# A change to a kernel

A Trainium2 kernel in Tile. Each change is traced through the code before it is run; then its result is given, and at the end why.

## The inputs

The reference program's inputs, by name, type and shape:

~~~text
L0_attn_x: float32 [8, 256, 128]
L0_attn_in_w: float32 [256, 128]
L0_attn_in_b: float32 [256]
L0_attn_conv_w: float32 [256, 1, 4]
L0_attn_conv_b: float32 [256]
L0_attn_xp_w: float32 [32, 256]
L0_attn_xp_b: float32 [32]
L0_attn_out_w: float32 [128, 16]
L0_attn_out_b: float32 [128]
L0_ffn_w1_w: float32 [512, 128]
L0_ffn_w1_s: float32 [512]
L0_ffn_w2_w: float32 [512, 128]
L0_ffn_w2_s: float32 [512]
L0_ffn_h1_w: float32 [512, 512]
L0_ffn_h1_s: float32 [512]
L0_ffn_h2_w: float32 [512, 512]
L0_ffn_h2_s: float32 [512]
L0_ffn_w3_w: float32 [128, 512]
L0_ffn_w3_s: float32 [128]
L1_attn_wq: float32 [128, 1024]
L1_attn_wk: float32 [128, 1024]
L1_attn_wv: float32 [128, 1024]
L1_attn_wo: float32 [1024, 128]
L1_attn_W1: float32 [16, 64, 64]
L1_attn_b1: float32 [16, 1, 64]
L1_attn_theta: float32 [16, 64, 1]
L1_attn_theta_bias: float32 [16, 1, 1]
L1_attn_alpha: float32 [64]
L1_attn_gamma: float32 [16, 1, 64]
L1_attn_beta: float32 [16, 1, 64]
L1_ffn_gate_w: float32 [8, 128]
L1_ffn_gate_b: float32 [8]
L1_ffn_w1: float32 [8, 128, 512]
L1_ffn_b1: float32 [8, 512]
L1_ffn_w2: float32 [8, 512, 128]
L1_ffn_b2: float32 [8, 128]
L1_ffn_sw1: float32 [128, 512]
L1_ffn_sb1: float32 [512]
L1_ffn_sw2: float32 [512, 128]
L1_ffn_sb2: float32 [128]
~~~

## The kernel

This version passes the check below. Parts that the changes do not touch are left out, as marked.

~~~python
from contextlib import ExitStack
import numpy as np
import concourse.bacc as bacc
import concourse.bass as bass
import concourse.tile as tile
from concourse import mybir
from concourse._compat import with_exitstack
from concourse.bass_utils import run_bass_kernel_spmd
from concourse.masks import make_identity
F32 = mybir.dt.float32
AF = mybir.ActivationFunctionType
ALU = mybir.AluOpType
AX = mybir.AxisListType
P = 128
B, S, D = 8, 256, 128
NS = 16
DI = 256
FF = 512
H, HD, K = 16, 64, 64
HH = H // 2
NCH = S // K
NBP = B // 2
HC = H * HD
E = 8
NE = E + 1
TB = NBP * P
NT = NCH * NBP
NJ = 2 * B * S // P + E - 1
GJ = 3
NG = NJ // GJ
CAP = B * S
NXG = E * CAP + (NJ - 2 * B * S // P) * P
SLOTS = (0, 2, 3, 5, 1, 4)
EARLY, ROUTE = 8, 5
FFN = ((0, 8), (1, 8), (2, 8), (3, 8), (4, 2))
SHARED = ((4, 4), (5, 4), (14, 2), (15, 4), (16, 2))
ROUTED = ((6, 4), (7, 6), (8, 6), (9, 6), (10, 6), (11, 6), (12, 6))
FETCHES = ((13, 8), (14, 8), (15, 8), (16, 8))
C_EW2, C_EB1, C_EB2 = FF, 2 * FF, 2 * FF + 4
NEW = C_EB2 + D
I32 = mybir.dt.int32
C_INB, C_CW, C_CB = 0, 2, 10
C_W1S, C_W2S, C_H1S, C_H2S = 12, 16, 20, 24
C_ALPHA, C_INVK = 28, 29
NCOL = C_INVK + 1
R_XPB, R_OUTB, R_GB = 0, 32, 160
NRA = 184
R_B1, R_BE = 0, HC
R_G, R_TH = 0, HC
@with_exitstack
def tile_two_layers(ctx: ExitStack, tc: tile.TileContext, t: dict, out: bass.AP):
    nc = tc.nc
    const = ctx.enter_context(tc.tile_pool(name="const", bufs=1))
    small = ctx.enter_context(tc.tile_pool(name="small", bufs=2))
    ps1 = ctx.enter_context(tc.tile_pool(name="ps1", bufs=4, space=bass.MemoryType.PSUM))
    ps2 = ctx.enter_context(tc.tile_pool(name="ps2", bufs=2, space=bass.MemoryType.PSUM))
    side = {}
    side_ctx = ExitStack()
    side["ffn"] = side_ctx.enter_context(tc.tile_pool(name="ffn", bufs=1, side="right"))
    def bank(name):
        return ps1.tile([P, 512], F32, tag="bank", name=name)
    def two_banks(name):
        return ps2.tile([P, 2, 512], F32, tag="two", name=name)
    def resident(name, shape):
        return const.tile(shape, F32, tag=name, name=name)
    def resident_i(name, shape):
        return const.tile(shape, I32, tag=name, name=name)
    def load(name, shape, pool=const):
        sb = pool.tile(shape, F32, tag=name, name=name)
        nc.sync.dma_start(out=sb, in_=t[name])
        return sb
    ident = resident("ident", [P, P])
    make_identity(nc, ident)
    neg_half = resident("neg_half", [P, H])
    nc.gpsimd.memset(neg_half, -0.5)
    block_ones = resident("block_ones", [P, P])
    nc.gpsimd.memset(block_ones, 0.0)
    nc.gpsimd.memset(block_ones[0:64, 0:64], 1.0)
    nc.gpsimd.memset(block_ones[64:128, 64:128], 1.0)
    earlier = resident("earlier", [P, P])
    nc.gpsimd.memset(earlier, 1.0)
    nc.gpsimd.affine_select(
        out=earlier, in_=earlier, compare_op=ALU.is_gt, fill=0.0, base=0, pattern=[[1, P]],
        channel_multiplier=-1,
    )
    all_ones = resident("all_ones", [P, P])
    nc.gpsimd.memset(all_ones, 1.0)
    restart = resident("restart", [P, E, NBP])
    nc.gpsimd.memset(restart, 1.0)
    nc.gpsimd.memset(restart[:, :, 0:1], 0.0)
    rank = resident("rank", [P, E])
    room = resident("room", [P, E])
    free = resident("free", [P, E])
    for e in range(E):
        nc.gpsimd.memset(rank[:, e : e + 1], float(E - e))
        nc.gpsimd.memset(room[:, e : e + 1], float(e * CAP))
        nc.gpsimd.memset(free[:, e : e + 1], float(e * CAP))
    x1 = [resident(f"x1_{n}", [P, NBP, D]) for n in range(NCH)]
    xnT = [resident(f"xnT_{n}", [P, NBP, P]) for n in range(NCH)]
    xg_dram = tc.dram_tile([NXG, D], F32, name="xg_dram")
    yg_dram = tc.dram_tile([NJ * P, D], F32, name="yg_dram")
    turn = []
    def transfer(**what):
        ins = nc.gpsimd.indirect_dma_start(**what).ins
        tc.add_manual_dep(
            ins, turn[0].name,
            mybir.DependencyInfo(mybir.DependencyClass.NoSync, mybir.DependencyReason.DATA),
            reason="in turn",
        )
        return ins
    def rsqrt(dst, src, scale, eps, width):
        v = small.tile([P, H], F32, tag="rs_v", name="rs_v")
        nc.gpsimd.tensor_scalar(v[:, :width], src, scale, eps, ALU.mult, ALU.add)
        turn[:] = [nc.gpsimd.tensor_tensor(dst, v[:, :width], neg_half[:, :width], ALU.pow).ins]
    pending = []
    def later(f):
        pending.append(f)
    def flush():
        now, pending[:] = pending[:], []
        for f in now:
            f()
    def flush_all():
        while pending:
            flush()
    def ln_stats(src):
        st = small.tile([P, NBP, 6], F32, tag="ln_st", name="ln_st")
        mv = small.tile([P, NBP, 2], F32, tag="ln_mv", name="ln_mv")
        for i in range(NBP):
            nc.vector.bn_stats(st[:, i, :], src[:, i, :])
            nc.vector.bn_aggr(mv[:, i, :], st[:, i, :])
        rstd = small.tile([P, NBP], F32, tag="ln_r", name="ln_r")
        rsqrt(rstd, mv[:, :, 1], 1.0, 1e-5, NBP)
        return mv, rstd
    def ln_apply_T(src, stats, xn, dstT):
        mv, rstd = stats
        pt = bank("ln_pt").rearrange("p (i q) -> p i q", i=NBP)
        for i in range(NBP):
            nc.vector.tensor_scalar(
                xn[:, i, :], src[:, i, :], mv[:, i, 0:1], rstd[:, i : i + 1], ALU.subtract, ALU.mult
            )
            nc.tensor.transpose(pt[:, i, :], xn[:, i, :], ident)
        nc.scalar.copy(dstT, pt)
    ffn = side["ffn"]
    nc.sync.dma_start(out=x1[0], in_=t["x"][0])
    cols = load("cols", [P, NCOL])
    w1 = load("w1", [P, FF], ffn)
    w2 = load("w2", [P, FF], ffn)
    rows_a = resident("rows_a", [P, NRA])
    nc.sync.dma_start(out=rows_a, in_=t["rows_a"].partition_broadcast(P))
    slot = resident_i("slot", [P, NT, 2])
    slot_f = resident("slot_f", [P, NT, 2])
    wgt = resident("wgt", [P, NT, 2])
    eta = resident("eta", [P, NCH, NBP, H])
    te = resident("te", [P, 1])
    kc = resident("kc", [P, D])
    gw = resident("gw", [P, E + H])
    ready = []
    def scatter(tt, k, rows):
        ins = transfer(
            out=xg_dram,
            out_offset=bass.IndirectOffsetOnAxis(ap=slot[:, tt, k : k + 1], axis=0),
            in_=rows,
            in_offset=None,
        )
        tc.declare_no_dep(ins, group="scatter", reason="distinct rows")
        tc.add_to_no_dep_group("scatter", ins)
    def ffn_steps(n):
        s = {}
        def first(m):
            if m == 0:
                s["g"] = ffn.tile([P, 4, TB], F32, tag="g", name="g", bufs=2)
            ms = slice(m * P, (m + 1) * P)
            p1 = bank("p1")
            nc.tensor.matmul(p1, lhsT=w1[:, ms], rhs=xnT[n], start=True, stop=True)
            p2 = bank("p2")
            nc.tensor.matmul(p2, lhsT=w2[:, ms], rhs=xnT[n], start=True, stop=True)
            gs = ffn.tile([P, TB], F32, tag="gs", name="gs", bufs=2)
            nc.scalar.activation(gs, p1, AF.Silu, scale=cols[:, C_W1S + m : C_W1S + m + 1])
            later(
                lambda: nc.vector.scalar_tensor_tensor(
                    s["g"][:, m, :], p2, cols[:, C_W2S + m : C_W2S + m + 1], gs, ALU.mult, ALU.mult
                )
            )
        def hidden(w, c, src, dst, m):
            if m == 0:
                s[dst] = ffn.tile([P, 4, TB], F32, tag="g", name=dst, bufs=2)
            pm = bank("pm")
            for k in range(4):
                nc.tensor.matmul(
                    pm, lhsT=w[:, k, m * P : (m + 1) * P], rhs=s[src][:, k, :],
                    start=(k == 0), stop=(k == 3),
                )
            nc.scalar.activation(s[dst][:, m, :], pm, AF.Gelu, scale=cols[:, c + m : c + m + 1])
        def mix(half):
            if half == 0:
                s["po"] = bank("po0")
                nc.tensor.matmul(
                    s["po"], lhsT=ysp[:, n].rearrange("p x k -> p (x k)"),
                    rhs=out_w.rearrange("p b d -> p (b d)"), start=True, stop=False,
                )
            for bp in (2 * half, 2 * half + 1):
                for k in range(4):
                    nc.tensor.matmul(
                        s["po"][:, bp * D : (bp + 1) * D], lhsT=s["g2"][:, k, bp * P : (bp + 1) * P],
                        rhs=w3[:, k, :], start=False, stop=(bp == NBP - 1 and k == 3),
                    )
            if half == 1:
                later(residual)
        def residual():
            nc.vector.tensor_tensor(
                x1[n], x1[n], s["po"].rearrange("p (b d) -> p b d", b=NBP), ALU.add
            )
            s["stats"] = ln_stats(x1[n])
            later(norm)
        def norm():
            s["xn"] = const.tile([P, NBP, D], F32, tag="xn1", name="xn1")
            ln_apply_T(x1[n], s["stats"], s["xn"], xnT[n])
            nc.gpsimd.tensor_tensor(x1[n], x1[n], kc[:, None, :].to_broadcast([P, NBP, D]), ALU.add)
            later(gates)
        def gates():
            s["pg"] = bank("pg")[:, : NBP * (E + H)].rearrange("p (b c) -> p b c", b=NBP)
            for bp in range(NBP):
                nc.tensor.matmul(s["pg"][:, bp, :], lhsT=xnT[n][:, bp, :], rhs=gw, start=True, stop=True)
            later(scores)
        def scores():
            sg = small.tile([P, NBP, E + H], F32, tag="sg", name="sg")
            nc.vector.tensor_tensor(
                sg, s["pg"], rows_a[:, None, R_GB : R_GB + E + H].to_broadcast([P, NBP, E + H]), ALU.add
            )
            nc.scalar.activation(sg, sg, AF.Sigmoid)
            later(lambda: rates(sg))
        def rates(sg):
            nc.vector.tensor_scalar(eta[:, n], sg[:, :, E : E + H], te, None, ALU.mult)
            s["s"] = sg[:, :, 0:E]
            work = const.tile([P, 7, NBP * E], F32, tag="rt", name="rt")
            s["w"] = [work[:, i, :] for i in range(7)]
            choose(0)
            later(lambda: choose(1))
        def t_e(ap):
            return ap.rearrange("p (t e) -> p t e", e=E)
        def e_t(ap):
            return ap.rearrange("p (e t) -> p e t", e=E)
        mine = slice(n * NBP, (n + 1) * NBP)
        def choose(k):
            shape = [P, NBP, E]
            left = t_e(s["w"][2]) if k else s["s"]
            m = wgt[:, mine, k]
            nc.vector.tensor_reduce(m, left, AX.X, ALU.max)
            eq = t_e(s["w"][k])
            nc.vector.tensor_tensor(eq, left, m.unsqueeze(2).to_broadcast(shape), ALU.is_equal)
            nc.vector.tensor_tensor(eq, eq, rank[:, None, :].to_broadcast(shape), ALU.mult)
            mr = small.tile([P, NBP], F32, tag="tk_mr", name="tk_mr")
            nc.vector.tensor_reduce(mr, eq, AX.X, ALU.max)
            nc.vector.tensor_tensor(eq, eq, mr.unsqueeze(2).to_broadcast(shape), ALU.is_equal)
            if k == 0:
                nc.vector.scalar_tensor_tensor(t_e(s["w"][2]), eq, -4.0, s["s"], ALU.mult, ALU.add)
            else:
                sel = s["w"][3]
                nc.vector.tensor_tensor(sel, s["w"][0], s["w"][1], ALU.add)
                s["pn"] = bank("pn")[:, : 2 * NBP * E].rearrange("p (a c) -> p a c", a=2)
                nc.tensor.matmul(s["pn"][:, 0, :], lhsT=all_ones, rhs=sel, start=True, stop=True)
                nc.tensor.matmul(s["pn"][:, 1, :], lhsT=earlier, rhs=sel, start=True, stop=True)
                later(find_slots)
        def find_slots():
# ... lines 265 to 288 left out
    with tc.tile_pool(name="l0", bufs=1) as l0, tc.tile_pool(name="l0b", bufs=2) as l0b:
# ... lines 290 to 293 left out
        xp_w = l0.tile([P, 2, 2 * NS + 1], F32, tag="xp_w", name="xp_w")
# ... lines 295 to 299 left out
        rows_g = l0.tile([P, 2 * HC], F32, tag="rows_g", name="rows_g")
        nc.sync.dma_start(out=rows_g, in_=t["rows_g"].partition_broadcast(P))
        w3 = load("w3", [P, 4, D], ffn)
        w3s = l0.tile([P, D], F32, tag="w3s", name="w3s")
        nc.sync.dma_start(out=w3s, in_=t["w3s"].partition_broadcast(P))
        out_w = ffn.tile([P, NBP, D], F32, tag="out_w", name="out_w")
# ... lines 306 to 310 left out
        wv = load("wv", [P, HC])
        rows_b = resident("rows_b", [P, 2 * HC])
        nc.sync.dma_start(out=rows_b, in_=t["rows_b"].partition_broadcast(P))
        W0 = load("W1", [P, HH, HD])
# ... lines 315 to 320 left out
        zeros = l0.tile([P, D], F32, tag="zeros", name="zeros")
# ... lines 322 to 326 left out
        def layernorm0(n):
            xn = l0b.tile([P, NBP, D], F32, tag="ln_xn", name="ln_xn")
            ln_apply_T(x1[n], ln_stats(x1[n]), xn, xnT[n])
            nc.gpsimd.tensor_tensor(
                x1[n], x1[n], rows_a[:, None, R_OUTB : R_OUTB + D].to_broadcast([P, NBP, D]), ALU.add
            )
# ... lines 333 to 340 left out
        for half in range(2):
            hp = l0b.tile([P, B, S + 3], F32, tag="hp", name="hp")
# ... lines 343 to 354 left out
            hc = l0.tile([P, B, S], F32, tag=f"hc_{half}", name=f"hc_{half}")
# ... lines 356 to 372 left out
        abT = l0.tile([P, 2, 2, P], F32, tag="abT", name="abT")
        for j in range(2):
# ... lines 375 to 381 left out
            xp = l0b.tile([P, B, 2 * NS], F32, tag="xp", name="xp")
# ... lines 383 to 386 left out
            ab = l0b.tile([P, 2, 2, NBP, NS], F32, tag="ab", name="ab")
            by_parity = "p (bp par) s -> p par bp s"
            ea = l0b.tile([P, B, NS], F32, tag="ea", name="ea")
# ... lines 390 to 399 left out
        ys = l0.tile([P, S], F32, tag="ys", name="ys")
# ... lines 401 to 404 left out
        ysp = ffn.tile([P, NCH, 2, K], F32, tag="ysp", name="ysp")
# ... lines 406 to 419 left out
        beta = rows_b[:, R_BE : R_BE + HC].rearrange("p (h d) -> p h d", h=H)
# ... lines 421 to 426 left out
        for src, groups in ((W0, HH), (B0, H)):
            m = small.tile([P, H], F32, tag="cmean", name="cmean")[:, :groups]
# ... lines 429 to 434 left out
        for hp in range(HH):
# ... lines 436 to 440 left out
        bpad = l0.tile([P, HH, P], F32, tag="bpad", name="bpad")
        nc.gpsimd.tensor_copy(bpad, headT[:, 1, :].unsqueeze(2).to_broadcast([P, HH, P]))
        pf2 = bank("pf2")[:, 0:D]
        for hp in range(HH):
# ... lines 445 to 459 left out
    l1 = ctx.enter_context(tc.tile_pool(name="l1", bufs=1, reuse_waits="tile"))
    l1b = ctx.enter_context(tc.tile_pool(name="l1b", bufs=2, reuse_waits="tile"))
    def open_moe():
        side_ctx.close()
        side["moe"] = ctx.enter_context(tc.tile_pool(name="moe", bufs=2, side="right", reuse_waits="tile"))
    wrow = resident_i("wrow", [P, NJ])
    xrow = resident_i("xrow", [P, NJ])
    yslot = resident_i("yslot", [P, NT, 2])
    def routing_steps():
        r = {}
        def work(name):
            return side["moe"].tile([P, NEW], F32, tag="ew", name=name, bufs=4)
# ... lines 472 to 480 left out
            r["tiles"] = w[:, 100 : 100 + E]
# ... lines 482 to 487 left out
            n_tiles, last, past = r["tiles"], r["last"], r["past"]
# ... lines 489 to 493 left out
            nc.vector.tensor_reduce(n_tiles, r["full"], AX.X, ALU.add)
# ... lines 495 to 503 left out
        def rows():
            past, first, row = r["past"], r["first"], r["row"]
            nc.vector.tensor_tensor(
                past, past, r["tiles"][:, None, :].to_broadcast([P, NJ, E]), ALU.mult
            )
            nc.vector.tensor_reduce(first, past, AX.X, ALU.add)
            nc.vector.tensor_tensor(first, r["count"], first, ALU.subtract)
            nc.vector.tensor_scalar(first, first, float(P), None, ALU.mult)
            nc.vector.scalar_tensor_tensor(first, row, float(CAP // P), first, ALU.mult, ALU.add)
            nc.vector.tensor_copy(xrow, first)
        def results():
            step = r["last"][:, 0 : E - 1]
            nc.vector.tensor_scalar(step, r["tiles"][:, 0 : E - 1], float(P), -float(CAP), ALU.mult, ALU.add)
# ... lines 517 to 529 left out
        def weights():
            tot = small.tile([P, NT], F32, tag="tk_tot", name="tk_tot")
            nc.vector.tensor_tensor(tot, wgt[:, :, 0], wgt[:, :, 1], ALU.add)
            nc.vector.tensor_scalar(tot, tot, 1e-6, None, ALU.add)
            nc.vector.reciprocal(tot, tot)
            nc.vector.tensor_tensor(wgt, wgt, tot.unsqueeze(2).to_broadcast([P, NT, 2]), ALU.mult)
        return [constants, tiles, rows, results, weights]
    def shared_steps(n, half):
        held = {}
        pairs = slice(2 * half, 2 * half + 2)
        def first():
            held["hid"] = side["moe"].tile([P, 4, 2 * P], F32, tag="hid", name="hid", bufs=1)
            for i in range(2):
                pm = bank("pm1").rearrange("p (m q) -> p m q", m=2)
                for j in range(2):
                    m = 2 * i + j
                    nc.tensor.matmul(
                        pm[:, j, :], lhsT=shared_w[:, m * P : (m + 1) * P], rhs=xnT[n][:, pairs, :],
                        start=True, stop=True,
                    )
                for j in range(2):
                    m = 2 * i + j
                    nc.scalar.activation(
                        held["hid"][:, m, :], pm[:, j, :], AF.Gelu,
                        bias=shared_w[:, C_EB1 + m : C_EB1 + m + 1],
                    )
        def second():
            py = bank("py")[:, : 2 * D]
            for i in range(2):
                for m in range(4):
                    nc.tensor.matmul(
                        py[:, i * D : (i + 1) * D], lhsT=held["hid"][:, m, i * P : (i + 1) * P],
                        rhs=shared_w[:, C_EW2 + m * D : C_EW2 + (m + 1) * D],
                        start=(m == 0), stop=(m == 3),
                    )
            x = x1[n][:, pairs, :]
            nc.vector.scalar_tensor_tensor(
                x, py.rearrange("p (b d) -> p b d", b=2), 0.1, x, ALU.mult, ALU.add
            )
        return [first, second]
    ew, xg, xgT, hidden, ysum, unsummed, unstored = {}, {}, {}, {}, {}, [], []
    def expert_weights(j):
        if j < NJ:
            w = side["moe"].tile([P, NEW], F32, tag="ew", name=f"ew_{j}", bufs=4)
            r = nc.sync.value_load(wrow[0:1, j : j + 1], min_val=0, max_val=E * P)
            nc.sync.dma_start(out=w, in_=t["moe_w"][bass.ds(r, P), :])
            ew[j] = w
    def routed_tokens(g):
        if g < NG:
            xg[g] = side["moe"].tile([P, GJ, D], F32, tag="xg", name="xg", bufs=3)
            for i in range(GJ):
                j = g * GJ + i
                r = nc.sync.value_load(xrow[0:1, j : j + 1], min_val=0, max_val=NXG - P)
                nc.sync.dma_start(out=xg[g][:, i, :], in_=xg_dram[bass.ds(r, P), :])
    def routed_tokens_T(g):
        if g < NG:
            pt = bank("pxg")[:, : GJ * P].rearrange("p (j q) -> p j q", j=GJ)
            src = xg.pop(g)
            for j in range(GJ):
                nc.tensor.transpose(pt[:, j, :], src[:, j, :], ident)
            xgT[g] = side["moe"].tile([P, GJ, P], F32, tag="xgT", name="xgT")
            nc.vector.tensor_copy(xgT[g], pt)
    def routed_first(j):
        w = ew[j]
        ph = bank("phd")
        hid = side["moe"].tile([P, 4, P], F32, tag="rhid", name="rhid")
        for m in range(4):
            ms = slice(m * P, (m + 1) * P)
            nc.tensor.matmul(
                ph[:, ms], lhsT=w[:, ms], rhs=xgT[j // GJ][:, j % GJ, :], start=True, stop=True
            )
        for m in range(4):
            ms = slice(m * P, (m + 1) * P)
            nc.scalar.activation(
                hid[:, m, :], ph[:, ms], AF.Gelu, bias=w[:, C_EB1 + m : C_EB1 + m + 1]
            )
        hidden[j] = hid
    def routed_second(j):
        w = ew[j]
        hid = hidden.pop(j)
        py = bank("pyr")[:, :D]
        for m in range(4):
            nc.tensor.matmul(
                py, lhsT=hid[:, m, :], rhs=w[:, C_EW2 + m * D : C_EW2 + (m + 1) * D],
                start=(m == 0), stop=(m == 3),
            )
        unsummed.append((j, py))
    def routed_sums():
        for j, py in unsummed:
            g, i = divmod(j, GJ)
            if i == 0:
                ysum[g] = side["moe"].tile([P, GJ, D], F32, tag="ys", name="ys")
            nc.vector.tensor_tensor(ysum[g][:, i, :], py, ew.pop(j)[:, C_EB2:NEW], ALU.add)
            if i == GJ - 1:
                unstored.append(g)
        unsummed.clear()
    def store_results():
        while unstored:
            g = unstored.pop()
            nc.sync.dma_start(
                out=yg_dram[g * GJ * P : (g + 1) * GJ * P, :].rearrange("(j p) d -> p j d", p=P),
                in_=ysum.pop(g),
            )
    def load_first_tiles():
        routed_tokens(0)
        for j in range(3):
            expert_weights(j)
        routed_tokens(1)
    def routed_step(j):
        if j == 0:
            routed_tokens_T(0)
            routed_first(0)
        if j % GJ == 0:
            routed_tokens(j // GJ + 2)
        store_results()
        routed_sums()
        expert_weights(j + 3)
        if j % GJ == 1:
            routed_tokens_T(j // GJ + 1)
        if j + 1 < NJ:
            routed_first(j + 1)
        if j < NJ:
            routed_second(j)
        if j == NJ:
            store_results()
    fetched = []
    def fetch(tt, k):
        y = side["moe"].tile([P, D], F32, tag="yc", name="yc", bufs=6)
        transfer(
            out=y, out_offset=None, in_=yg_dram,
            in_offset=bass.IndirectOffsetOnAxis(ap=yslot[:, tt, k : k + 1], axis=0),
        )
        fetched.append((tt, k, y))
    def add_fetched(keep):
        while len(fetched) > keep:
            tt, k, y = fetched.pop(0)
            n, bp = divmod(tt, NBP)
            nc.vector.scalar_tensor_tensor(
                x1[n][:, bp, :], y, wgt[:, tt, k : k + 1], x1[n][:, bp, :], ALU.mult, ALU.add
            )
    Wst = [l1.tile([P, 2, HH, HD], F32, tag=f"W_{bp}", name=f"W_{bp}") for bp in range(NBP)]
    Bst = [l1.tile([P, H, HD], F32, tag=f"B_{bp}", name=f"B_{bp}") for bp in range(NBP)]
    def heads(ap):
        return ap.rearrange("p (h d) -> p h d", h=H)
    def full(ap):
        return ap.rearrange("p a b -> p (a b)")
    def project(xT, w, name):
        pp = two_banks(name)
        for j in range(2):
            nc.tensor.matmul(pp[:, j, :], lhsT=xT, rhs=w[:, j * 512 : (j + 1) * 512], start=True, stop=True)
        return heads(full(pp))
    def transpose_pairs(src, name, bufs=2):
        pt = full(two_banks(f"p{name}")).rearrange("p (h q) -> p h q", h=HH)
        for hp in range(HH):
            nc.tensor.transpose(
                pt[:, hp, :], src[:, 2 * hp : 2 * hp + 2, :].rearrange("p a c -> p (a c)"), ident
            )
        dst = l1b.tile([P, HH, P], F32, tag=name, name=name, bufs=bufs)
        nc.scalar.copy(dst, pt)
        return dst
    queries = {}
    def query_pairs(c, h0):
        if c not in queries:
            queries[c] = l1b.tile([P, HH, 2 * P], F32, tag="xqT", name="xqT")
        n, half = divmod(c, 2)
        pq = full(two_banks("pq")).rearrange("p (h q) -> p h q", q=2 * P)
        for i in range(HH // 2):
            nc.tensor.matmul(
                pq[:, i, :], lhsT=wq[:, (h0 + i) * P : (h0 + i + 1) * P],
                rhs=xnT[n][:, 2 * half : 2 * half + 2, :], start=True, stop=True,
            )
        nc.scalar.copy(queries[c][:, h0 : h0 + HH // 2, :], pq)
    def apply_W(xT, t0, W, name):
        pz = two_banks(name)
        z4 = pz.rearrange("p a (h d) -> p a h d", h=HH)
        for hp in range(HH):
            for b in range(2):
                for a in range(2):
                    ra, rb = slice(a * 64, a * 64 + 64), slice(b * 64, b * 64 + 64)
                    nc.tensor.matmul(
                        z4[rb, a, hp, :], lhsT=xT[ra, hp, t0 + b * 64 : t0 + b * 64 + 64],
                        rhs=W[ra, hp, :] if W is W0 else W[ra, b, hp, :], start=True, stop=True,
                    )
        return z4
    def add_bias(dst, z4, bias):
        by_pair = "p (h a) d -> p h a d"
        nc.vector.tensor_tensor(
            dst.rearrange(by_pair, a=2), z4.rearrange("p a h d -> p h a d"),
            bias.rearrange(by_pair, a=2), ALU.add,
        )
    def per_head(ap):
        return ap.unsqueeze(2).to_broadcast([P, H, HD])
    def square(z):
        sq = l1b.tile([P, H, HD], F32, tag="scr", name="sq")
        nc.scalar.activation(sq, z, AF.Square)
        return sq
    def inverse_std(sq):
        v = small.tile([P, H], F32, tag="var", name="var")
        nc.vector.tensor_reduce(v, sq, AX.X, ALU.add)
        r = small.tile([P, H], F32, tag="rstd", name="rstd")
        rsqrt(r, v, 1.0 / HD, 1e-6, H)
        return r
    class Unit:
        def __init__(self, u):
            self.u = u
            self.n, self.bp = divmod(u, NBP)
        def old(self):
            return (W0, B0) if self.n == 0 else (Wst[self.bp], Bst[self.bp])
        def keys(self):
            self.xk = l1b.tile([P, H, HD], F32, tag="xk", name="xk", bufs=3)
            nc.scalar.copy(self.xk, project(xnT[self.n][:, self.bp, :], wk, "pk"))
        def keys_T(self):
            self.xkT = transpose_pairs(self.xk, "xkT", bufs=1)
        def queries(self):
            query_pairs(self.u // 2, HH // 2 * (self.u % 2))
        def target(self):
            self.t = l1b.tile([P, H, HD], F32, tag="u", name="u", bufs=1)
            nc.vector.tensor_tensor(
                self.t, beta, project(xnT[self.n][:, self.bp, :], wv, "pv"), ALU.subtract
            )
        def apply_keys(self):
            self.z4 = apply_W(self.xkT, 0, self.old()[0], "pz")
        def states(self):
            self.xh = l1b.tile([P, H, HD], F32, tag="xh", name="xh")
            add_bias(self.xh, self.z4, self.old()[1])
            self.sq = square(self.xh)
        def states_std(self):
            self.r = inverse_std(self.sq)
        def normalise(self):
            nc.vector.tensor_tensor(self.xh, self.xh, per_head(self.r), ALU.mult)
            self.er = small.tile([P, H], F32, tag="er", name="er")
            nc.vector.tensor_tensor(self.er, self.r, eta[:, self.n, self.bp, :], ALU.mult)
            self.g = l1b.tile([P, H, HD], F32, tag="gx", name="gx")
            nc.gpsimd.tensor_tensor(self.g, self.xh, gam2, ALU.mult)
            turn[:] = [nc.gpsimd.tensor_tensor(self.g, self.g, self.t, ALU.add).ins]
        def means(self):
            self.s1 = small.tile([P, H], F32, tag="s1", name="s1")
            nc.vector.tensor_reduce(self.s1, self.g, AX.X, ALU.add)
            scr = l1b.tile([P, H, HD], F32, tag="scr", name="scr")
            nc.vector.tensor_tensor(scr, self.g, self.xh, ALU.mult)
            self.s2 = small.tile([P, H], F32, tag="s2", name="s2")
            nc.vector.tensor_reduce(self.s2, scr, AX.X, ALU.add)
            nc.vector.tensor_scalar(self.s1, self.s1, 1.0 / HD, None, ALU.mult)
            nc.vector.tensor_scalar(self.s2, self.s2, 1.0 / HD, None, ALU.mult)
        def gradient(self):
            nc.vector.tensor_tensor(self.xh, self.xh, per_head(self.s2), ALU.mult)
            nc.vector.tensor_tensor(self.g, self.g, self.xh, ALU.subtract)
            nc.vector.tensor_tensor(self.g, self.g, per_head(self.s1), ALU.subtract)
            nc.vector.tensor_tensor(self.g, self.g, per_head(self.er), ALU.mult)
        def steps_of_W(self):
            g = self.g
            self.pw = two_banks("pw")
            w4 = self.pw.rearrange("p b (h d) -> p b h d", h=HH)
            for hp in range(HH):
                for a in range(2):
                    for b in range(2):
                        ra, rb = slice(a * 64, a * 64 + 64), slice(b * 64, b * 64 + 64)
                        nc.tensor.matmul(
                            w4[ra, b, hp, :], lhsT=self.xk[rb, 2 * hp + a, :], rhs=g[rb, 2 * hp + a, :],
                            start=True, stop=True,
                        )
            self.w4 = w4
            self.pb = two_banks("pb")
            for j in range(2):
                nc.tensor.matmul(
                    self.pb[:, j, :], lhsT=block_ones, rhs=full(g[:, j * HH : (j + 1) * HH, :]),
                    start=True, stop=True,
                )
        def update(self):
            W, b = self.old()
            if self.n == 0:
                W = W0[:, None].to_broadcast([P, 2, HH, HD])
            nc.vector.tensor_tensor(Wst[self.bp], W, self.w4, ALU.subtract)
            nc.vector.tensor_tensor(Bst[self.bp], b, heads(full(self.pb)), ALU.subtract)
        def apply_queries(self):
            self.z4 = apply_W(queries[self.u // 2], self.u % 2 * P, Wst[self.bp], "pzq")
        def outputs(self):
            self.o = l1b.tile([P, H, HD], F32, tag="o", name="o", bufs=1)
            add_bias(self.o, self.z4, Bst[self.bp])
            self.sq = square(self.o)
        def outputs_std(self):
            self.r = inverse_std(self.sq)
        def normalise_outputs(self):
            nc.vector.tensor_tensor(self.o, self.o, per_head(self.r), ALU.mult)
        def outputs_T(self):
            self.oT = transpose_pairs(self.o, "oT", bufs=1)
        def mix_heads(self):
            self.po = bank("po1")[:, :D]
            for hp in range(HH):
                nc.tensor.matmul(
                    self.po, lhsT=self.oT[:, hp, :], rhs=wo[:, hp, :], start=(hp == 0), stop=False
                )
            nc.tensor.matmul(
                self.po, lhsT=xnT[self.n][:, self.bp, :], rhs=wqo, start=False, stop=True
            )
        def residual(self):
            x = x1[self.n][:, self.bp, :]
            nc.vector.tensor_tensor(x, x, self.po, ALU.add)
    units = NCH * NBP
    fill = {u: [] for u in range(units + 2)}
    moves = {u: [] for u in range(units + 2)}
    steps = ffn1[EARLY:] + ffn_steps(2) + ffn_steps(3)
    for turn_u, k in FFN:
        fill[turn_u] += [steps.pop(0) for _ in range(k)]
    fill[ROUTE - 1] += [open_moe]
    route = routing_steps()
    shared = [step for n in range(NCH) for half in range(2) for step in shared_steps(n, half)]
    for turn_u, k in SHARED:
        fill[turn_u] += [shared.pop(0) for _ in range(k)]
    fill[ROUTE] += route
    routed = [lambda j=j: routed_step(j) for j in range(NJ + 1)]
    for turn_u, k in ROUTED:
        fill[turn_u] += [routed.pop(0) for _ in range(k)]
    fetches = [lambda tt=tt, k=k: fetch(tt, k) for tt in range(NT) for k in range(2)]
    for turn_u, k in FETCHES:
        moves[turn_u] += [fetches.pop(0) for _ in range(k)]
    ctx.enter_context(tc.manual_schedule(engines={mybir.EngineType.DVE}))
    live = {0: Unit(0)}
    live[0].keys()
    live[0].keys_T()
    live[0].queries()
    live[0].apply_keys()
    for u in range(units + 2):
        new = Unit(u + 1) if u + 1 < units else None
        if new:
            live[u + 1] = new
        z, g, o = live.get(u), live.get(u - 1), live.pop(u - 2, None)
        todo = fill[u]
        ready += moves[u]
        def transfers(k):
            add_fetched(3)
            for _ in range(min(k, len(ready))):
                ready.pop(0)()
        slots = [0] * len(SLOTS)
        for k in range(len(todo)):
            slots[SLOTS[k % len(SLOTS)]] += 1
        def filler():
            flush()
            for _ in range(slots.pop(0)):
                flush()
                todo.pop(0)()
        if z:
            z.states()
        if new:
            new.keys()
        if g:
            g.means()
        filler()
        if new:
            new.keys_T()
# ... lines 880 to 886 left out
        filler()
        if new:
            new.queries()
        if o:
            o.outputs_T()
        if g:
            g.gradient()
        filler()
        if o:
            o.mix_heads()
        if z:
            z.normalise()
        transfers(3)
# ... lines 900 to 915 left out
        transfers(2)
    while ready:
        transfers(3)
    add_fetched(0)
    for n in range(NCH):
        nc.sync.dma_start(out=out[n], in_=x1[n])
def _f(a):
    return np.ascontiguousarray(np.asarray(a))
def _by_tile(x):
    return _f(x.reshape(NBP, 2, NCH, K, D).transpose(2, 1, 3, 0, 4).reshape(NCH, P, NBP, D))
def _chunks(v):
    return v.reshape(-1, P).T
def _layouts(i):
    i = {k: np.asarray(v) for k, v in i.items()}
# ... lines 930 to 932 left out
    cols = np.concatenate(
        [
            _chunks(i[a + "in_b"]), conv_w, _chunks(i[a + "conv_b"]),
            _chunks(i[f + "w1_s"]), _chunks(i[f + "w2_s"]), _chunks(i[f + "h1_s"]), _chunks(i[f + "h2_s"]),
            np.tile(i[q + "alpha"], 2)[:, None], np.tile(inv_k, 2)[:, None],
        ],
        axis=1,
    )
    rows_a = np.concatenate(
        [i[a + "xp_b"], i[a + "out_b"], i[m + "gate_b"], i[q + "theta_bias"].reshape(-1)]
    )
    rows_b = np.concatenate([i[q + k].reshape(-1) for k in ("b1", "beta")])
    rows_g = np.concatenate([i[q + k].reshape(-1) for k in ("gamma", "theta")])
    def k_major(w):
        return w.reshape(-1, P, w.shape[-1]).transpose(1, 0, 2)
# ... lines 948 to 956 left out
        axis=2,
# ... lines 958 to 984 left out
def kernel(**inputs):
    arrays = _layouts(inputs)
    nc = bacc.Bacc("TRN2", target_bir_lowering=False, num_devices=1)
    t = {
        k: nc.dram_tensor(f"in_{k}", v.shape, mybir.dt.from_np(v.dtype), kind="ExternalInput").ap()
        for k, v in arrays.items()
    }
    out = nc.dram_tensor("out", (NCH, P, NBP, D), F32, kind="ExternalOutput").ap()
# ... lines 993 to 998 left out
~~~

## The check

Each version is built for the chip and then run in the instruction-level simulator with its race detector on. The run must end, and the outputs must be finite and agree with the reference within bounds. A version can fail by a data race, a semaphore race, a deadlock, NaN or inf, wrong values, a read of memory that it has not written, or a refusal by the build. The simulator fills memory that was never written with NaN and refuses most reads of bytes that still belong to an earlier tile. Tile gives a tile its slot at its first write; tiles of one tag take their slots in the order in which the code first writes them, while other ready work may be reordered; a deadlock over slots is found when the kernel is built.

## Change 1, to the kernel above

~~~diff
--- before.py
+++ after.py
@@ -31,6 +31,7 @@
 CAP = B * S
 NXG = E * CAP + (NJ - 2 * B * S // P) * P
 SLOTS = (0, 2, 3, 5, 1, 4)
+KEEP = 1
 EARLY, ROUTE = 8, 5
 FFN = ((0, 8), (1, 8), (2, 8), (3, 8), (4, 2))
 SHARED = ((4, 4), (5, 4), (14, 2), (15, 4), (16, 2))
@@ -83,6 +84,10 @@
         out=earlier, in_=earlier, compare_op=ALU.is_gt, fill=0.0, base=0, pattern=[[1, P]],
         channel_multiplier=-1,
     )
+    per_hd = resident("per_hd", [P, 2, H])
+    nc.gpsimd.memset(per_hd, 1.0 / HD)
+    minus_one = resident("minus_one", [P, 1])
+    nc.gpsimd.memset(minus_one, -1.0)
     all_ones = resident("all_ones", [P, P])
     nc.gpsimd.memset(all_ones, 1.0)
     restart = resident("restart", [P, E, NBP])
@@ -131,15 +136,18 @@
         rstd = small.tile([P, NBP], F32, tag="ln_r", name="ln_r")
         rsqrt(rstd, mv[:, :, 1], 1.0, 1e-5, NBP)
         return mv, rstd
+    def transpose_tokens(xn, dstT):
+        pt = bank("ln_pt").rearrange("p (i q) -> p i q", i=NBP)
+        for i in range(NBP):
+            nc.tensor.transpose(pt[:, i, :], xn[:, i, :], ident)
+        nc.scalar.copy(dstT, pt)
     def ln_apply_T(src, stats, xn, dstT):
         mv, rstd = stats
-        pt = bank("ln_pt").rearrange("p (i q) -> p i q", i=NBP)
         for i in range(NBP):
             nc.vector.tensor_scalar(
                 xn[:, i, :], src[:, i, :], mv[:, i, 0:1], rstd[:, i : i + 1], ALU.subtract, ALU.mult
             )
-            nc.tensor.transpose(pt[:, i, :], xn[:, i, :], ident)
-        nc.scalar.copy(dstT, pt)
+        transpose_tokens(xn, dstT)
     ffn = side["ffn"]
     nc.sync.dma_start(out=x1[0], in_=t["x"][0])
     cols = load("cols", [P, NCOL])
@@ -213,8 +221,12 @@
             s["stats"] = ln_stats(x1[n])
             later(norm)
         def norm():
-            s["xn"] = const.tile([P, NBP, D], F32, tag="xn1", name="xn1")
-            ln_apply_T(x1[n], s["stats"], s["xn"], xnT[n])
+            xn = s["xn"] = const.tile([P, NBP, D], F32, tag="xn1", name="xn1")
+            mv, rstd = s["stats"]
+            shape = [P, NBP, D]
+            nc.vector.tensor_tensor(xn, x1[n], mv[:, :, 0:1].to_broadcast(shape), ALU.subtract)
+            nc.vector.tensor_tensor(xn, xn, rstd.unsqueeze(2).to_broadcast(shape), ALU.mult)
+            transpose_tokens(xn, xnT[n])
             nc.gpsimd.tensor_tensor(x1[n], x1[n], kc[:, None, :].to_broadcast([P, NBP, D]), ALU.add)
             later(gates)
         def gates():
@@ -588,7 +600,7 @@
             for j in range(GJ):
                 nc.tensor.transpose(pt[:, j, :], src[:, j, :], ident)
             xgT[g] = side["moe"].tile([P, GJ, P], F32, tag="xgT", name="xgT")
-            nc.vector.tensor_copy(xgT[g], pt)
+            nc.scalar.copy(xgT[g], pt)
     def routed_first(j):
         w = ew[j]
         ph = bank("phd")
@@ -653,20 +665,25 @@
         if j == NJ:
             store_results()
     fetched = []
-    def fetch(tt, k):
-        y = side["moe"].tile([P, D], F32, tag="yc", name="yc", bufs=6)
+    def fetch(n, k, bp):
+        if bp == 0:
+            fetched.append((n, k, side["moe"].tile([P, NBP, D], F32, tag="yc", name="yc", bufs=3)))
+        y = fetched[-1][2]
         transfer(
-            out=y, out_offset=None, in_=yg_dram,
-            in_offset=bass.IndirectOffsetOnAxis(ap=yslot[:, tt, k : k + 1], axis=0),
+            out=y[:, bp, :], out_offset=None, in_=yg_dram,
+            in_offset=bass.IndirectOffsetOnAxis(
+                ap=yslot[:, n * NBP + bp, k : k + 1], axis=0
+            ),
         )
-        fetched.append((tt, k, y))
+        if bp == NBP - 1:
+            whole.append(fetched.pop())
+    whole = []
     def add_fetched(keep):
-        while len(fetched) > keep:
-            tt, k, y = fetched.pop(0)
-            n, bp = divmod(tt, NBP)
-            nc.vector.scalar_tensor_tensor(
-                x1[n][:, bp, :], y, wgt[:, tt, k : k + 1], x1[n][:, bp, :], ALU.mult, ALU.add
-            )
+        while len(whole) > keep:
+            n, k, y = whole.pop(0)
+            w = wgt[:, n * NBP : (n + 1) * NBP, k].unsqueeze(2).to_broadcast([P, NBP, D])
+            nc.vector.tensor_tensor(y, y, w, ALU.mult)
+            nc.vector.tensor_tensor(x1[n], x1[n], y, ALU.add)
     Wst = [l1.tile([P, 2, HH, HD], F32, tag=f"W_{bp}", name=f"W_{bp}") for bp in range(NBP)]
     Bst = [l1.tile([P, H, HD], F32, tag=f"B_{bp}", name=f"B_{bp}") for bp in range(NBP)]
     def heads(ap):
@@ -699,18 +716,22 @@
                 rhs=xnT[n][:, 2 * half : 2 * half + 2, :], start=True, stop=True,
             )
         nc.scalar.copy(queries[c][:, h0 : h0 + HH // 2, :], pq)
-    def apply_W(xT, t0, W, name):
+    def apply_W(xT, t0, W, name, stop=True):
         pz = two_banks(name)
         z4 = pz.rearrange("p a (h d) -> p a h d", h=HH)
+        opened = []
         for hp in range(HH):
             for b in range(2):
                 for a in range(2):
                     ra, rb = slice(a * 64, a * 64 + 64), slice(b * 64, b * 64 + 64)
-                    nc.tensor.matmul(
+                    ins = nc.tensor.matmul(
                         z4[rb, a, hp, :], lhsT=xT[ra, hp, t0 + b * 64 : t0 + b * 64 + 64],
-                        rhs=W[ra, hp, :] if W is W0 else W[ra, b, hp, :], start=True, stop=True,
-                    )
-        return z4
+                        rhs=W[ra, hp, :] if W is W0 else W[ra, b, hp, :],
+                        start=stop or hp == 0, stop=stop,
+                    ).ins
+                    if hp == HH - 1:
+                        opened.append(ins)
+        return z4, opened
     def add_bias(dst, z4, bias):
         by_pair = "p (h a) d -> p h a d"
         nc.vector.tensor_tensor(
@@ -733,6 +754,7 @@
         def __init__(self, u):
             self.u = u
             self.n, self.bp = divmod(u, NBP)
+            self.opened = []
         def old(self):
             return (W0, B0) if self.n == 0 else (Wst[self.bp], Bst[self.bp])
         def keys(self):
@@ -741,14 +763,17 @@
         def keys_T(self):
             self.xkT = transpose_pairs(self.xk, "xkT", bufs=1)
         def queries(self):
-            query_pairs(self.u // 2, HH // 2 * (self.u % 2))
+            if self.n < NCH - 1:
+                query_pairs(self.u // 2, HH // 2 * (self.u % 2))
+            elif self.u % 2 == 0:
+                query_pairs(self.u // 2, 0)
+                query_pairs(self.u // 2, HH // 2)
         def target(self):
             self.t = l1b.tile([P, H, HD], F32, tag="u", name="u", bufs=1)
-            nc.vector.tensor_tensor(
-                self.t, beta, project(xnT[self.n][:, self.bp, :], wv, "pv"), ALU.subtract
-            )
+            nc.scalar.copy(self.t, project(xnT[self.n][:, self.bp, :], wv, "pv"))
+            turn[:] = [nc.gpsimd.tensor_tensor(self.t, beta, self.t, ALU.subtract).ins]
         def apply_keys(self):
-            self.z4 = apply_W(self.xkT, 0, self.old()[0], "pz")
+            self.z4, _ = apply_W(self.xkT, 0, self.old()[0], "pz")
         def states(self):
             self.xh = l1b.tile([P, H, HD], F32, tag="xh", name="xh")
             add_bias(self.xh, self.z4, self.old()[1])
@@ -763,20 +788,57 @@
             nc.gpsimd.tensor_tensor(self.g, self.xh, gam2, ALU.mult)
             turn[:] = [nc.gpsimd.tensor_tensor(self.g, self.g, self.t, ALU.add).ins]
         def means(self):
-            self.s1 = small.tile([P, H], F32, tag="s1", name="s1")
+            s12 = small.tile([P, 2, H], F32, tag="s12", name="s12")
+            self.s1, self.s2 = s12[:, 0], s12[:, 1]
             nc.vector.tensor_reduce(self.s1, self.g, AX.X, ALU.add)
             scr = l1b.tile([P, H, HD], F32, tag="scr", name="scr")
             nc.vector.tensor_tensor(scr, self.g, self.xh, ALU.mult)
-            self.s2 = small.tile([P, H], F32, tag="s2", name="s2")
             nc.vector.tensor_reduce(self.s2, scr, AX.X, ALU.add)
-            nc.vector.tensor_scalar(self.s1, self.s1, 1.0 / HD, None, ALU.mult)
-            nc.vector.tensor_scalar(self.s2, self.s2, 1.0 / HD, None, ALU.mult)
+            nc.vector.tensor_tensor(s12, s12, per_hd, ALU.mult)
         def gradient(self):
             nc.vector.tensor_tensor(self.xh, self.xh, per_head(self.s2), ALU.mult)
             nc.vector.tensor_tensor(self.g, self.g, self.xh, ALU.subtract)
             nc.vector.tensor_tensor(self.g, self.g, per_head(self.s1), ALU.subtract)
-            nc.vector.tensor_tensor(self.g, self.g, per_head(self.er), ALU.mult)
+            ins = nc.vector.tensor_tensor(self.g, self.g, per_head(self.er), ALU.mult).ins
+            for before in self.opened:
+                tc.add_manual_dep(
+                    ins, before.name,
+                    mybir.DependencyInfo(mybir.DependencyClass.Sync, mybir.DependencyReason.DATA),
+                    reason="one bank",
+                )
+        def cross(self):
+            if self.n < NCH - 1:
+                return
+            pa = two_banks("pa")
+            a4 = pa.rearrange("p a (h q) -> p a h q", h=HH)
+            q, t0 = queries[self.u // 2], self.u % 2 * P
+            for hp in range(HH):
+                for b in range(2):
+                    for a in range(2):
+                        ra, rb = slice(a * 64, a * 64 + 64), slice(b * 64, b * 64 + 64)
+                        nc.tensor.matmul(
+                            a4[rb, a, hp, :], lhsT=self.xkT[ra, hp, b * 64 : b * 64 + 64],
+                            rhs=q[ra, hp, t0 + b * 64 : t0 + b * 64 + 64], start=True, stop=True,
+                        )
+            at = side["moe"].tile([P, NEW], F32, tag="ew", name="at", bufs=4)[:, :HC]
+            nc.scalar.activation(at, full(pa), AF.Identity, bias=minus_one, scale=-1.0)
+            self.at = at.rearrange("p (a h q) -> p a h q", a=2, h=HH)
+        def open_queries(self):
+            if self.n == NCH - 1:
+                self.z4, self.opened = apply_W(
+                    queries[self.u // 2], self.u % 2 * P, Wst[self.bp], "pzq", stop=False
+                )
         def steps_of_W(self):
+            if self.n == NCH - 1:
+                for hp in range(HH):
+                    for a in range(2):
+                        for b in range(2):
+                            rb = slice(b * 64, b * 64 + 64)
+                            nc.tensor.matmul(
+                                self.z4[rb, a, hp, :], lhsT=self.at[rb, a, hp, :],
+                                rhs=self.g[rb, 2 * hp + a, :], start=False, stop=(hp == HH - 1),
+                            )
+                return
             g = self.g
             self.pw = two_banks("pw")
             w4 = self.pw.rearrange("p b (h d) -> p b h d", h=HH)
@@ -796,13 +858,16 @@
                     start=True, stop=True,
                 )
         def update(self):
+            if self.n == NCH - 1:
+                return
             W, b = self.old()
             if self.n == 0:
                 W = W0[:, None].to_broadcast([P, 2, HH, HD])
             nc.vector.tensor_tensor(Wst[self.bp], W, self.w4, ALU.subtract)
             nc.vector.tensor_tensor(Bst[self.bp], b, heads(full(self.pb)), ALU.subtract)
         def apply_queries(self):
-            self.z4 = apply_W(queries[self.u // 2], self.u % 2 * P, Wst[self.bp], "pzq")
+            if self.n < NCH - 1:
+                self.z4, _ = apply_W(queries[self.u // 2], self.u % 2 * P, Wst[self.bp], "pzq")
         def outputs(self):
             self.o = l1b.tile([P, H, HD], F32, tag="o", name="o", bufs=1)
             add_bias(self.o, self.z4, Bst[self.bp])
@@ -840,7 +905,10 @@
     routed = [lambda j=j: routed_step(j) for j in range(NJ + 1)]
     for turn_u, k in ROUTED:
         fill[turn_u] += [routed.pop(0) for _ in range(k)]
-    fetches = [lambda tt=tt, k=k: fetch(tt, k) for tt in range(NT) for k in range(2)]
+    fetches = [
+        lambda n=n, k=k, bp=bp: fetch(n, k, bp)
+        for n in range(NCH) for k in range(2) for bp in range(NBP)
+    ]
     for turn_u, k in FETCHES:
         moves[turn_u] += [fetches.pop(0) for _ in range(k)]
     ctx.enter_context(tc.manual_schedule(engines={mybir.EngineType.DVE}))
@@ -857,7 +925,7 @@
         todo = fill[u]
         ready += moves[u]
         def transfers(k):
-            add_fetched(3)
+            add_fetched(KEEP)
             for _ in range(min(k, len(ready))):
                 ready.pop(0)()
         slots = [0] * len(SLOTS)
@@ -870,6 +938,7 @@
                 todo.pop(0)()
         if z:
             z.states()
+            z.cross()
         if new:
             new.keys()
         if g:
@@ -890,6 +959,7 @@
         if o:
             o.outputs_T()
         if g:
+            g.open_queries()
             g.gradient()
         filler()
         if o:
~~~

### Trace

1. Hunks in order.
- `KEEP = 1`; residents `per_hd` [128,2,16] and `minus_one` [128,1].
- `transpose_tokens` split off; `norm` uses two broadcast `tensor_tensor` (tags `xn1`, `bank`).
- `xgT` copy moves to ScalarE.
- `fetch`/`add_fetched`: tag `yc` becomes [128,4,128], bufs 3; list `whole`.
- `apply_W` gains `stop`, returns `opened` (tag `two`).
- `queries`: both halves at once for n = 3 (tag `xqT`).
- `target`: ScalarE copy, GpSimd subtract, resets `turn`.
- `means`: tile `s12`. `gradient`: Sync edges to `opened`.
- `cross` (tag `two` as `pa`, tag `ew` as `at`), `open_queries`, and n = 3 branches of `steps_of_W`, `update`, `apply_queries`.
- New fetch order; calls `z.cross()` and `g.open_queries()`.

2. Small hunks. `per_hd` and `minus_one` are memset before any use. `s12[:, 0]` and `s12[:, 1]` are both written before the multiply. `norm` computes (x − mean)·rstd as before, all inputs from partition 0. In `target` ScalarE reads PSUM, and GpSimd sees only `beta` and `self.t`, both SBUF; the sign beta − pv is kept. ScalarE may read `pt`.

3. Is the last-chunk algebra right? Old: q(W − kᵀg) + b − Σg, summed per 64-token block by `block_ones`. New: qW + b + (−k·q − 1)g. `a4[rb, a, hp, :]` contracts `xkT[ra, hp, ..]` with `q[ra, hp, ..]` over head 2hp+a, giving [key token, query token]; `scale=-1.0` with `bias=minus_one` gives −k·q − 1. `lhsT=self.at[rb, a, hp, :]` against `self.g[rb, 2 * hp + a, :]` sums over key tokens into `z4[rb, a, hp, :]`. `update` returns, so `Wst` and `Bst` hold the chunk-2 state, as the formula needs. The two forms agree.

4. Are the reads of `cross` written and still owned? Unit 12 runs `cross` in turn 12. `xkT` (bufs 1) was written in turn 11, and `z.cross()` stands ahead of `new.keys_T()`. `queries[6]` gets h0 = 0 and h0 = 4 in turn 11; unit 13 reads it at t0 = 128, and `queries[7]` is filled in turn 13 for units 14 and 15. The `xqT` tiles are first written in the same turns as before.

5. Written-bits in `pzq`. With `stop=False`, `start` holds for hp = 0 only: four matmuls, (b, a) → bank a, partitions 64b..64b+63. The Trainium skill, "PSUM — Partial Sum Buffer", states that a first matmul clears the bits of the whole bank on the quadrants it writes, and that later groups on disjoint columns then overwrite. So hp = 1..7 overwrite columns 64..511 and set their bits, and the 32 matmuls of `steps_of_W` add. The four starts cover four disjoint bank-and-quadrant sets; none clears another's bits.

6. Do row tiles meet in a bank? In `cross` and `apply_W` row tile a writes bank a only. In `steps_of_W` row tile b writes bank a, partitions rb. For a ≠ b this is the bank and quadrant that row tile a wrote in `open_queries`. The last `gradient` instruction waits on the four hp = 7 matmuls (argument order as in `transfer`), and every closing matmul reads `self.g`. The Trainium skill, "TensorE: Matmul & The Clock Gate", states that matmuls finish in program order, which covers hp 0..6. That pair is ordered.

7. Inside the closing loop: hp = 0, a = 0 issues b = 0 (rows 0–63, bank 0, partitions 0–63), then b = 1 (rows 64–127, bank 0, partitions 64–127), with no wait between; likewise up to hp = 7, a = 1. Two row tiles share a bank but never a quadrant or a byte. The Trainium skill, "PSUM — Partial Sum Buffer", gives the measured collision of row tiles for one bank and quadrant, and its rule guards by bank × quadrant, which `rb` satisfies. It also quotes the vendor's wider warning that row tiles may not share a bank at once. Under the measured unit the pair is clean; under the wider one it is a bank conflict. This is the open risk.

8. Does `at` deadlock tag `ew` (4 slots)? NJ = 32 + 7 = 39, and ROUTED totals 40 steps; turn 12 holds steps 34..39, one per `filler`. After step 33, ew_33..ew_36 fill the slots. `at` of unit 12 waits for ew_33, released by `routed_sums` in step 34. On VectorE only `states`, `means` and flushed work precede that sum, and none reads `at` or the tiles behind `pa`. ew_37 then waits for sum 34 (step 35) and is first read in step 36; ew_38 waits for sum 35 (step 36) and is first read in step 37. Each release precedes its reader. From turn 13 at most two `at` tiles are live. NEW = 1156 ≥ HC = 1024.

9. Tag `two` (2 slots). `pzq` is now held from `open_queries` to `outputs`, while `pw` and `pb` vanish for n = 3. The printed users `pa`, `pk`, `pxkT`, `pq`, `poT` are each freed by one ScalarE instruction and can pass through a single slot. `pz` is freed by `states` at the top of a turn. The places of `target`, `apply_keys`, `steps_of_W` and `outputs` are in lines left out, so a third held tile there cannot be tested.

10. Tag `yc` (3 slots). Each `transfers(k)` first trims `whole` to 1; one tile may be partly filled, and the printed k ≤ 3 opens at most one more: 3 live. With calls of 3: tile A gets bp 0–2; next call finishes A and opens B; next finishes B and opens C; next adds A, freeing it before D opens. All four slices are written before `whole.append`, and `add_fetched(0)` drains tile 8. `yslot[:, n * NBP + bp, k]` matches `wgt[:, n*NBP:(n+1)*NBP, k]`. The added `turn` target is traced before the transfers that follow it, so the edge points backwards.

11. Space. `moe` per partition: ew 4 × 4640 = 18560, hid 4096, xg 4608, xgT 3072, rhid 4096, ys 3072, yc 6144 = 43648 bytes, up 3072; `const` grows by about 160. The loads of several `const` and `ffn` tiles are left out, so the full total cannot be formed. PSUM stays at 4 + 2 × 2 = 8 banks.

12. Weighing. No fault is certain from the printed lines. The riskiest new access is the closing accumulation into `self.z4`: against the opening matmuls it is closed by the `"one bank"` Sync edge in `gradient`, and among its own row tiles by `rb`, which keeps them in separate quadrants. If the detector judges row tiles by whole bank, step 7 gives a conflict in turn 13; a slot deadlock on `two` or lack of SBUF rank well below. The forecast is a pass, by a narrow margin over that conflict.

Verdict before the run: it passes the check (chance of passing: 57 in 100).

### Result

The version passed the check.

## Why change 1 passed

A near version failed with a data race:

~~~text
PsumBankConflict: PSUM bank conflict (core 0): PE WRITE(pzq_5472) and the earlier PE WRITE(pzq_5472) both use PSUM bank 6, partitions 64-95, and nothing orders them: the earlier instruction is PE instruction #2524 and engine PE is only synchronized with PE instructions through #2484. PSUM collision: two Tensor Engine matmuls from different row tiles (stationary operands at SBUF partitions 0 and 64, tiling mode 64x64) write the same PSUM bank quadrant (partitions 64-127 and 64-127) without ordering. The PE array runs different row tiles of one tiling mode concurrently; on trn2 this is NRT error 1004 (PSUM_COLLISION) at 4 or more fp32 columns per matmul and silently wrong sums at 1-2 columns.
[cut]
~~~

From that version to this one (the hunks that bear on the fault; 2 others are left out):

~~~diff
--- before.py
+++ after.py
@@ -720,13 +720,17 @@
         pz = two_banks(name)
         z4 = pz.rearrange("p a (h d) -> p a h d", h=HH)
+        opened = []
         for hp in range(HH):
             for b in range(2):
                 for a in range(2):
                     ra, rb = slice(a * 64, a * 64 + 64), slice(b * 64, b * 64 + 64)
-                    nc.tensor.matmul(
+                    ins = nc.tensor.matmul(
                         z4[rb, a, hp, :], lhsT=xT[ra, hp, t0 + b * 64 : t0 + b * 64 + 64],
-                        rhs=W[ra, hp, :] if W is W0 else W[ra, b, hp, :], start=stop or hp == 0, stop=stop,
-                    )
-        return z4
+                        rhs=W[ra, hp, :] if W is W0 else W[ra, b, hp, :],
+                        start=stop or hp == 0, stop=stop,
+                    ).ins
+                    if hp == HH - 1:
+                        opened.append(ins)
+        return z4, opened
     def add_bias(dst, z4, bias):
         by_pair = "p (h a) d -> p h a d"
@@ -795,5 +800,11 @@
             nc.vector.tensor_tensor(self.g, self.g, self.xh, ALU.subtract)
             nc.vector.tensor_tensor(self.g, self.g, per_head(self.s1), ALU.subtract)
-            nc.vector.tensor_tensor(self.g, self.g, per_head(self.er), ALU.mult)
+            ins = nc.vector.tensor_tensor(self.g, self.g, per_head(self.er), ALU.mult).ins
+            for before in self.opened:
+                tc.add_manual_dep(
+                    ins, before.name,
+                    mybir.DependencyInfo(mybir.DependencyClass.Sync, mybir.DependencyReason.DATA),
+                    reason="one bank",
+                )
         def cross(self):
             if self.n < NCH - 1:
@@ -813,6 +824,19 @@
             nc.scalar.activation(at, full(pa), AF.Identity, bias=minus_one, scale=-1.0)
             self.at = at.rearrange("p (a h q) -> p a h q", a=2, h=HH)
+        def open_queries(self):
+            if self.n == NCH - 1:
+                self.z4, self.opened = apply_W(
+                    queries[self.u // 2], self.u % 2 * P, Wst[self.bp], "pzq", stop=False
+                )
         def steps_of_W(self):
             if self.n == NCH - 1:
+                for hp in range(HH):
+                    for a in range(2):
+                        for b in range(2):
+                            rb = slice(b * 64, b * 64 + 64)
+                            nc.tensor.matmul(
+                                self.z4[rb, a, hp, :], lhsT=self.at[rb, a, hp, :],
+                                rhs=self.g[rb, 2 * hp + a, :], start=False, stop=(hp == HH - 1),
+                            )
                 return
             g = self.g
@@ -843,15 +867,6 @@
             nc.vector.tensor_tensor(Bst[self.bp], b, heads(full(self.pb)), ALU.subtract)
         def apply_queries(self):
-            last = self.n == NCH - 1
-            self.z4 = apply_W(queries[self.u // 2], self.u % 2 * P, Wst[self.bp], "pzq", stop=not last)
-            if last:
-                for hp in range(HH):
-                    for a in range(2):
-                        for b in range(2):
-                            rb = slice(b * 64, b * 64 + 64)
-                            nc.tensor.matmul(
-                                self.z4[rb, a, hp, :], lhsT=self.at[rb, a, hp, :],
-                                rhs=self.g[rb, 2 * hp + a, :], start=False, stop=True,
-                            )
+            if self.n < NCH - 1:
+                self.z4, _ = apply_W(queries[self.u // 2], self.u % 2 * P, Wst[self.bp], "pzq")
         def outputs(self):
             self.o = l1b.tile([P, H, HD], F32, tag="o", name="o", bufs=1)
@@ -945,4 +960,5 @@
             o.outputs_T()
         if g:
+            g.open_queries()
             g.gradient()
         filler()
~~~

The weak place is tile `pzq` in the last chunk, written by two sets of matmuls. The opening set in `apply_W` writes `z4[rb, a, hp, :]` from row tile `ra`; the closing set writes the same slice from row tile `rb`. Where a ≠ b, two row tiles meet in one bank and quadrant.

The rule stands in the message: such writes collide unless ordered, and queue order on TensorE does not separate row tiles.

The near version issued both sets back to back in `apply_queries`. Its message names two writes of `pzq_5472`, operands at partitions 0 and 64, outputs at 64-127: the only pair that fits is an opening matmul with a = 0, b = 1 against a closing one with a = 0, b = 1.

Here `g.open_queries()` precedes `g.gradient()`. The last multiply of `gradient` takes Sync edges (`reason="one bank"`) to the four `hp == HH - 1` matmuls in `opened`, and every closing matmul reads `self.g`. As step 6 cites, matmuls complete in program order, which covers hp 0 to 6. In the earlier kernel row tile `a` alone wrote bank `a` of `pzq`. On a chip this version is not run.

The trace in hindsight. Step 6 decided it: it named the a ≠ b meeting in `pzq` and the edge that closes it.

Step 9 is true but incomplete where it says each printed user is "freed by one ScalarE instruction": `pa` has one reader, but it first needs an `ew` slot for `at`. Its list also omits `pv`, which `target` holds until the new ScalarE copy. Step 10 is loose but holds.

Steps 4, 9, 10 and 11 rested partly on left-out lines of the main loop or the loads. The pass settles those doubts on slots and space. It also settles step 7 for the checker, whose message judges by bank quadrant; the vendor's wider warning stays open for the chip.

To carry over. When matmuls are added that accumulate into a PSUM tile already written by 64-row tiles, list for each matmul the start partition of its operands and the bank and quadrant of its output. Where two row tiles of one tiling mode share a bank and quadrant, find a real wait or an explicit drain between them, since issue order on TensorE is not enough.
